# A change to a kernel

A Trainium2 kernel in raw Bass. Each change is traced through the code before it is run; then its result is given, and at the end why.

## The inputs

From the reference program:

~~~python
kernel_name = 'mk_gps_d2_gnn_r16_1d46fa'
~~~

The reference program's inputs, by name, type and shape:

~~~text
x: float32 [3125, 256]
src: int32 [100000]
dst: int32 [100000]
L0_gnn_W_ae: float32 [256, 512]
L0_gnn_b_ae: float32 [512]
L0_gnn_W1: float32 [512, 512]
L0_gnn_b1: float32 [512]
L0_gnn_W2: float32 [512, 256]
L0_gnn_b2: float32 [256]
L0_mix_Wq: float32 [256, 256]
L0_mix_Wkv: float32 [512, 256]
L0_mix_Wproj: float32 [256, 256]
L0_mix_bproj: float32 [256]
L0_ffn_W_gat: float32 [256, 16]
L0_ffn_att_src: float32 [4, 4]
L0_ffn_att_dst: float32 [4, 4]
L0_ffn_b_gat: float32 [16]
L0_ffn_ln_gamma: float32 [16]
L0_ffn_ln_beta: float32 [16]
L0_ffn_W1: float32 [4, 256, 512]
L0_ffn_b1: float32 [4, 512]
L0_ffn_W2: float32 [4, 512, 256]
L0_ffn_b2: float32 [4, 256]
L0_ffn_edge_index: int32 [2, 65536]
L1_gnn_W1: float32 [256, 256]
L1_gnn_W2: float32 [256, 256]
L1_mix_Wqkv: float32 [768, 256]
L1_mix_bqkv: float32 [768]
L1_mix_Wproj: float32 [256, 256]
L1_mix_bproj: float32 [256]
L1_mix_temperature: float32 [1, 8, 1, 1]
L1_ffn_Wr: float32 [256, 8]
L1_ffn_br: float32 [8]
L1_ffn_W1: float32 [8, 256, 256]
L1_ffn_b1: float32 [8, 256]
L1_ffn_g1: float32 [8, 256]
L1_ffn_be1: float32 [8, 256]
L1_ffn_m1: float32 [8, 256]
L1_ffn_v1: float32 [8, 256]
L1_ffn_W2: float32 [8, 256, 256]
L1_ffn_b2: float32 [8, 256]
L1_ffn_g2: float32 [8, 256]
L1_ffn_be2: float32 [8, 256]
L1_ffn_m2: float32 [8, 256]
L1_ffn_v2: float32 [8, 256]
L1_ffn_Wo: float32 [8, 256, 256]
L1_ffn_bo: float32 [8, 256]
~~~

## The kernel

This version passes the check below. Parts that the changes do not touch are left out, as marked.

~~~python
from contextlib import ExitStack, contextmanager
import concourse.bass as bass
from concourse import mybir
ALU = mybir.AluOpType
ACT = mybir.ActivationFunctionType
F32 = mybir.dt.float32
F32R = mybir.dt.float32r
BF16 = mybir.dt.bfloat16
FP16 = mybir.dt.float16
I32 = mybir.dt.int32
I16 = mybir.dt.int16
AX = mybir.AxisListType
RMAX = bass.bass_isa.ReduceOp.max
ds = bass.ds
# ... lines 15 to 17 left out
P = N // T
G = 5
TG = T // G
# ... lines 21 to 27 left out
GW = T * 25
# ... lines 29 to 33 left out
EXACT = 256.0
# ... lines 35 to 38 left out
SLOTS = 128
LISTROWS = ELIST // SLOTS + 125 + 1
LIST2 = LISTROWS * SLOTS
OWNERS = 125
DROPPED = 4095
PIECE = 16
# ... lines 45 to 53 left out
ACCS = 20
# ... lines 55 to 64 left out
X = DH + 1
def graph_kernel(nc, a, out):
    with ExitStack() as top:
# ... lines 68 to 79 left out
        ps = top.enter_context(nc.psum_tensor("ps", [128, 8, 512], F32))
        psflat = ps[:].rearrange("p b n -> p (b n)")
        adjacency = dram("adjacency", (T, 128, N))
        ranges_dram = dram("ranges_dram", (OWNERS, 2))
# ... lines 84 to 97 left out
        many_edges = keep("many_edges", [1, 1], I32)
# ... lines 99 to 166 left out
        code = sorting.enter_context(nc.sbuf_tensor("edge_code", [128, EW], F32))
        with ExitStack() as phase:
            def s(name, shape, dt=F32):
                return phase.enter_context(nc.sbuf_tensor(name, shape, dt))
            neg_group = s("neg_group", [128, OWNERS])
            col_iota = s("col_iota", [128, GW], I16)
            own_ident = s("own_ident", [128, TG, P + 1], BF16)
            loop_blocks = s("loop_blocks", [128, T - 1 + TG * GW], BF16)
            src_low = s("src_low", [128, CHUNKS_PAD])
            edge_key = s("edge_key", [128, CHUNKS_PAD])
            ranges_row = s("ranges_row", [1, OWNERS, 4], I32)
            with ExitStack() as prep, nc.Block() as block:
                def q(name, shape, dt=F32):
                    return prep.enter_context(nc.sbuf_tensor(name, shape, dt))
# ... lines 181 to 196 left out
                ranges_f = q("ranges_f", [1, OWNERS, 2])
                runs_sum = q("runs_sum", [1, OWNERS])
                runs_row = q("runs_row", [1, OWNERS])
# ... lines 200 to 230 left out
                def _(sp):
# ... lines 232 to 246 left out
                    sp.dma_start(ranges_dram, rng[0:OWNERS, :]).then_inc(range_out, 16)
# ... lines 248 to 257 left out
                def _(pool):
# ... lines 259 to 264 left out
                    iota(neg_group[:], [[-4096, OWNERS]], 0, 0)
                    iota(col_iota[:], [[1, GW]], 0, 0)
# ... lines 267 to 274 left out
                    nc.gpsimd.affine_select(out=tri[:], in_=tri[:], compare_op=ALU.is_gt, fill=0.0, base=0,
# ... lines 276 to 279 left out
                    nc.gpsimd.affine_select(out=loop_code[:], in_=loop_code[:], compare_op=ALU.is_gt, fill=0.0, base=N,
# ... lines 281 to 285 left out
                def _(pe):
                    for kind, edge_rows in enumerate((own_in_rows, local_in_rows, val_in_rows)):
                        pe.wait_ge(owned, kind + 1)
                        for i, (b, n) in enumerate(ROW_BLOCKS):
                            last = nc.tensor.transpose(psflat[:, kind * 1024 + b:kind * 1024 + b + n],
# ... lines 291 to 293 left out
                def _(act):
                    act.wait_ge(owned, 1)
                    nc.scalar.activation(row_parts[0][:], own_in_rows[:], ACT.Copy).then_inc(parts_out, 1)
                    for kind, edge_rows in enumerate((high_in_rows, low_in_rows)):
                        act.wait_ge(halved, kind + 1)
                        nc.scalar.activation(row_parts[1 + kind][:], edge_rows[:], ACT.Copy).then_inc(parts_out, 1)
                    for kind, to in enumerate((own_of, local_of)):
                        act.wait_ge(turned, kind + 1)
                        nc.scalar.activation(to[:], psflat[:, kind * 1024:kind * 1024 + EW], ACT.Copy)
                @block.vector
                def _(dve):
                    step = Steps(dve, dve_step)
                    def quotient(out, in_, d):
                        step(nc.vector.tensor_scalar(out, in_, -(d - 1) / 2, 1.0 / d, ALU.add, ALU.mult))
                        step(nc.vector.tensor_scalar(out, out, ROUND, ROUND, ALU.add, ALU.subtract))
                    dve.wait_ge(landed, 96)
                    dve.wait_ge(made, 12)
                    step(nc.vector.memset(own_ident[:], 0.0))
                    for k in range(TG):
                        own_cols = slice(k * OWN, (k + 1) * OWN)
                        step(nc.vector.tensor_copy(own_ident[:, k, own_cols], ident[:, own_cols]))
                    step(nc.vector.tensor_scalar(srcf[:], src_i[:], float(N - 1), None, ALU.min))
                    step(nc.vector.tensor_copy(dstf[:], dst_i[:]))
                    quotient(src_hi[:], srcf[:], P)
                    quotient(dst_hi[:], dstf[:], OWN)
                    step(nc.vector.tensor_scalar(neg_hi[:], dst_hi[:], -1.0, None, ALU.mult))
                    dve.sem_inc(keyed, 1)
                    step(nc.vector.scalar_tensor_tensor(src_low[:], src_hi[:], float(-P), srcf[:], ALU.mult, ALU.add))
                    step(nc.vector.scalar_tensor_tensor(edge_key[:], dstf[:], float(T), src_hi[:], ALU.mult, ALU.add))
                    step(nc.vector.scalar_tensor_tensor(edge_key[:], dst_hi[:], float(4096 - OWN * T), edge_key[:],
                                                        ALU.mult, ALU.add))
                    dve.wait_ge(reduced, 2)
                    step(nc.vector.tensor_scalar(touched[:], chunk_nmin[:], neg_col[:], None, ALU.is_ge))
                    step(nc.vector.scalar_tensor_tensor(touched[:], chunk_max[:], tile_col[:], touched[:],
                                                        ALU.is_ge, ALU.mult))
                    step(nc.vector.scalar_tensor_tensor(work[:], touched[:], -4096.0, chunk_iota[:],
                                                        ALU.mult, ALU.add))
                    step(nc.vector.tensor_reduce(rng[:, 0:1], work[:], AX.X, ALU.min))
                    step(nc.vector.tensor_scalar(rng[:, 0:1], rng[:, 0:1], 4096.0, float(CHUNKS), ALU.add, ALU.min))
                    step(nc.vector.scalar_tensor_tensor(work[:], chunk_iota[:], 1.0, touched[:], ALU.add, ALU.mult))
                    step(nc.vector.tensor_reduce(last[:], work[:], AX.X, ALU.max))
                    step(nc.vector.tensor_tensor(last[:], last[:], rng[:, 0:1], ALU.subtract))
                    step(nc.vector.tensor_scalar(last[:], last[:], 1.0 / RUN, (RUN - 1) / (2.0 * RUN), ALU.mult, ALU.add))
                    step(nc.vector.tensor_scalar(last[:], last[:], ROUND, ROUND, ALU.add, ALU.subtract))
                    step(nc.vector.tensor_scalar(rng[:, 1:2], last[:], 1.0, None, ALU.max))
                    dve.sem_inc(ranged, 1)
                    step(nc.vector.tensor_scalar(esrc[:], esrc_i[:], float(N - 1), None, ALU.min))
                    step(nc.vector.tensor_scalar(edst[:], edst_i[:], float(DROPPED), None, ALU.min))
                    quotient(own_in_rows[:], edst[:], OWN)
                    dve.sem_inc(owned, 1)
                    step(nc.vector.scalar_tensor_tensor(local_in_rows[:], own_in_rows[:], float(-OWN), edst[:],
                                                        ALU.mult, ALU.add))
                    dve.sem_inc(owned, 1)
                    step(nc.vector.tensor_scalar(val_in_rows[:], esrc[:], HERE, None, ALU.add))
                    dve.sem_inc(owned, 1)
                    quotient(high_in_rows[:], edst[:], DST_SPLIT)
                    dve.sem_inc(halved, 1)
                    step(nc.vector.scalar_tensor_tensor(low_in_rows[:], high_in_rows[:], float(-DST_SPLIT), edst[:],
                                                        ALU.mult, ALU.add))
                    dve.sem_inc(halved, 1)
                    dve.wait_ge(turned, 3)
                    dve.wait_ge(loops_marked, 1)
                    step(nc.vector.tensor_copy(code[:], psflat[:, 2048:2048 + EW]))
                    step(nc.vector.tensor_tensor(code[:, 0:LOOP_CHUNKS], code[:, 0:LOOP_CHUNKS], loop_code[:], ALU.add))
                    step(nc.vector.tensor_copy(code_i[:], code[:]))
                    step(nc.vector.tensor_copy(code[:], code_i[:].bitcast(FP16)))
                    step(nc.vector.tensor_scalar(pair_iota[:], part_iota[:], DST_SPLIT - 0.5, float(-DST_SPLIT), ALU.is_ge, ALU.mult))
                    step(nc.vector.tensor_tensor(pair_iota[:], pair_iota[:], part_iota[:], ALU.add))
                    dve.wait_ge(range_in, 16)
                    step(nc.vector.tensor_copy(ranges_row[:, :, 0], ranges_f[:, :, 0]))
                    step(nc.vector.tensor_copy(ranges_row[:, :, 1], ranges_f[:, :, 1]))
                    step(nc.vector.tensor_copy(runs_row[:], ranges_f[:, :, 1]))
                    step(nc.vector.tensor_tensor_scan(runs_sum[:], runs_row[:], runs_row[:], 0.0, ALU.add, ALU.max))
                    step(nc.vector.tensor_tensor(ranges_row[:, :, 2], runs_sum[:], runs_row[:], ALU.subtract))
                    step(nc.vector.tensor_copy(ranges_row[:, :, 3], runs_sum[:]))
            with ExitStack() as build, nc.Block() as block:
                def q(name, shape, dt=F32):
                    return build.enter_context(nc.sbuf_tensor(name, shape, dt))
                hot_src = q("hot_src", [128, RUN, P + 1], BF16)
                hot_key = q("hot_key", [128, RUN, GW], BF16)
                group_key = q("group_key", [128, TG, CHUNKS_PAD])
                counts = q("counts", [128, TG, GW])
                degree_part = q("degree_part", [T, N])
                degree_row = q("degree_row", [T, P])
                deg_sqrt = q("deg_sqrt", [P, T])
                apart_sq = q("src_apart_sq", [128, P], BF16)
                over = q("pair_over", [128, OWNERS])
                over_bias = q("pair_over_bias", [128, 1])
                over_junk = q("pair_over_junk", [128, TG, GW], BF16)
                deg_most = q("deg_most", [128, 1])
                deg_all = q("deg_all", [128, 1])
                most_ready = sem("deg_most_ready")
                most_reduced = sem("deg_most_reduced")
                prepared = sem("counts_zeroed")
                hot_ready = sem("hot_ready")
                keys_made = sem("group_keys_made")
                keys_used = sem("group_keys_used")
                squared = sem("src_squared")
                act_hot_ready = sem("act_hot_ready")
                hot_used = sem("hot_used")
                group_out = sem("group_out")
                stored = [sem(f"adj_stored{k}") for k in range(TG)]
                parts_in = sem("degree_parts")
# ... lines 397 to 404 stand in the diff
                        ranges_row[0:1, ds(group, 1), :].rearrange("a g n -> a (g n)"), engines=[engine])
                    return (nc.s_assert_within(values[0], 0, CHUNKS, skip_runtime_bounds_check_because=why),
                            nc.s_assert_within(values[1], 1, CHUNKS // RUN + 1, skip_runtime_bounds_check_because=why),
                            values[2] & 0xFFFF,
                            values[3] & 0xFFFF)
                @block.gpsimd
                def _(pool):
                    with pool.Fori(0, T) as tile:
                        for k in range(TG):
                            group = tile * TG + k
                            first, runs, _, _ = ranges_of(mybir.EngineType.Pool, group)
                            alone(pool, keys_used, group + 1)
                            with pool.Fori(0, runs) as i:
                                chunk = nc.s_assert_within(
                                    first + i * RUN, 0, CHUNKS_PAD - RUN, skip_runtime_bounds_check_because=(
                                        "a group's runs end with its last chunk, or a run after the first"))
                                nc.gpsimd.tensor_tensor(group_key[:, k, ds(chunk, RUN)], edge_key[:, ds(chunk, RUN)],
                                                        neg_group[:, ds(group, 1)].to_broadcast([128, RUN]), ALU.add).then_inc(keys_made, 1)
                    pool.wait_ge(most_ready, 2)
                    nc.gpsimd.partition_all_reduce(deg_all[:], deg_most[:], 128, RMAX).then_inc(most_reduced, 1)
                @block.vector
                def _(dve):
                    dve.sem_inc(keys_used, TG - 1)
                    nc.vector.memset(counts[:], 0.0).then_inc(prepared, 1)
                    nc.vector.memset(hot_src[:], 1.0).then_inc(prepared, 1)
                    nc.vector.memset(over_bias[:], -EXACT).then_inc(prepared, 1)
                    dve.wait_ge(prepared, 3)
                    with dve.Fori(0, T) as tile:
                        for k in range(TG):
                            group = tile * TG + k
                            first, runs, before, _ = ranges_of(mybir.EngineType.DVE, group)
                            with dve.Fori(0, runs) as i:
                                for j in range(RUN):
                                    chunk = nc.s_assert_within(
                                        first + i * RUN + j, 0, CHUNKS_PAD - 1, skip_runtime_bounds_check_because=(
                                            "a group's runs end with its last chunk, or a run after the first"))
                                    n = before + i
                                    dve.wait_ge(hot_used, n * RUN + (j + 1))
                                    if j < RUN - 1:
                                        nc.vector.tensor_scalar(hot_src[:, j, 0:P], col_iota[:, 0:P],
                                                                src_low[:, ds(chunk, 1)], None, ALU.is_equal)
                                    if j == 0:
                                        dve.wait_ge(keys_made, n + 1)
                                    nc.vector.tensor_scalar(hot_key[:, j, :], col_iota[:], group_key[:, k, ds(chunk, 1)],
                                                            None, ALU.is_equal).then_inc(hot_ready, 1)
                            alone(dve, hot_ready, before * RUN + 1)
                            dve.sem_inc(keys_used, 1)
                    dve.wait_ge(parts_in, 16)
                    nc.vector.tensor_reduce(degree_row[:], degree_part[:].rearrange("t (d s) -> t d s", s=T), AX.X,
                                            ALU.add).then_inc(parts_summed, 1)
                    dve.wait_ge(sqrt_ready, 1)
                    nc.vector.reciprocal(dinv[:], deg_sqrt[:])
                    nc.vector.memset(deg_most[:], 0.0).then_inc(most_ready, 1)
                    dve.wait_ge(most_ready, 1)
                    nc.vector.tensor_reduce(deg_most[0:P, :], over[0:P, :], AX.X, ALU.max).then_inc(most_ready, 1)
                    dve.wait_ge(most_reduced, 1)
                    nc.vector.tensor_scalar(many_edges[:], deg_all[0:1, :], 0.0, None, ALU.is_gt)
                @block.tensor
                def _(pe):
                    pe.sem_inc(hot_used, RUN)
                    with pe.Fori(0, T) as tile:
# ... lines 466 to 474 stand in the diff
                            with pe.Fori(0, runs) as i:
                                for j in range(RUN):
# ... lines 477 to 483 stand in the diff
                    pe.wait_ge(parts_summed, 1)
                    nc.tensor.transpose(ps[0:P, 7, 0:T], degree_row[:], ident[0:T, 0:T]).then_inc(deg_ready, 1)
                @block.scalar
                def _(act):
                    act.dma_start(xres[:], a["x"].rearrange("(t p) c -> p t c", p=P)).then_inc(x_landed, 16)
                    act.wait_ge(prepared, 3)
                    act.sem_inc(group_out, TG)
                    for k in range(TG):
                        act.sem_inc(stored[k], 16)
                    def make_sources(group):
                        first, runs, before, upto = ranges_of(mybir.EngineType.Activation, group)
                        with act.Fori(0, runs) as i:
                            act.wait_ge(act_hot_ready, before + i + 1)
                            chunk = nc.s_assert_within(
                                first + i * RUN + (RUN - 1), 0, CHUNKS_PAD - 1, skip_runtime_bounds_check_because=(
                                    "a group's runs end with its last chunk, or a run after the first"))
                            nc.scalar.activation(apart_sq[:], col_iota[:, 0:P], ACT.Square,
                                                 bias=src_low[:, ds(chunk, 1)], scale=-1.0).then_inc(squared, 1)
                            act.wait_ge(squared, before + i + 1)
                            act.wait_ge(hot_used, (before + i) * RUN + RUN)
                            nc.scalar.activation(hot_src[:, RUN - 1, 0:P], apart_sq[:], ACT.Relu,
                                                 bias=ones[:, 0:1], scale=-1.0).then_inc(act_hot_ready, 1)
                        return upto
                    def take_out(tile, k, upto):
                        group = tile * TG + k
# ... lines 509 to 518 stand in the diff
                    with act.Fori(0, T - 1) as tile:
                        for k in range(TG):
                            make_sources(tile * TG + k + 1)
                            _, _, _, upto = ranges_of(mybir.EngineType.Activation, tile * TG + k)
                            take_out(tile, k, upto)
                    for k in range(TG):
                        if k < TG - 1:
                            make_sources((T - 1) * TG + k + 1)
                        _, _, _, upto = ranges_of(mybir.EngineType.Activation, (T - 1) * TG + k)
                        take_out(T - 1, k, upto)
                    act.wait_ge(deg_ready, 1)
                    nc.scalar.activation(deg_sqrt[:], ps[0:P, 7, 0:T], ACT.Sqrt, bias=ones[0:P, 0:1]).then_inc(sqrt_ready, 1)
                @block.sync
                def _(sp):
                    with sp.Fori(0, T) as tile:
                        for k in range(TG):
                            alone(sp, group_out, tile * TG + (k + TG + 1))
                            sp.dma_start(adjacency[ds(tile, 1), :, k * GW:(k + 1) * GW].rearrange("a p n -> (a p) n"),
                                         counts[:, k, :]).then_inc(stored[k], 16)
                    for k in range(TG):
                        sp.wait_ge(stored[k], T * 16 + 16)
                    sp.dma_start(degree_part[:], adjacency[:, P, :]).then_inc(parts_in, 16)
                    sp.wait_ge(parts_in, 16)
        class FoldedWeights:
            def __init__(self, w, b, stack, flat):
                self.w, self.b = w, b
                self.w_ae = flat[:, 0:2 * HID].rearrange("p (c n) -> p c n", c=2)
                self.w_aeT = flat[:, 2 * HID:4 * HID].rearrange("p (k n) -> p k n", k=4)
                self.w1 = flat[:, 4 * HID:8 * HID].rearrange("p (k n) -> p k n", k=4)
                self.b_ae = stack.enter_context(nc.sbuf_tensor("b_ae", [128, 4], F32))
                self.landed = sem("fold_landed")
                self.turned = sem("fold_turned")
                self.turned_out = sem("fold_turned_out")
                self.folded = sem("folded")
                self.folded_out = sem("folded_out")
            def load(self, sp):
                with nc.allow_non_contiguous_dma(reason="biases as columns"):
                    for dst, src in ((self.w_ae, weight(a["L0_gnn_W_ae"])), (self.b_ae, column_chunks("L0_gnn_b_ae")),
                                     (self.w1, weight(a["L0_gnn_W1"]))):
                        sp.dma_start(dst[:], src).then_inc(self.landed, 16)
            def tensor(self, pe):
                pe.wait_ge(self.landed, 48)
                for c in range(2):
                    for k in range(4):
                        last = nc.tensor.transpose(ps[:, 5 + c, k * 128:(k + 1) * 128],
                                                   self.w_ae[:, c, k * 128:(k + 1) * 128], ident[:])
                    last.then_inc(self.turned, 1)
                pe.wait_ge(self.turned_out, 2)
                for c in range(2):
                    for k in range(4):
                        last = nc.tensor.matmul(ps[:, 5 + c, :], self.w_aeT[:, k, c * 128:(c + 1) * 128], self.w1[:, k, :],
                                                start=(k == 0), stop=(k == 3))
                    last.then_inc(self.folded, 1)
                for k in range(4):
                    last = nc.tensor.matmul(ps[0:1, 7, :], self.b_ae[:, k:k + 1], self.w1[:, k, :], start=(k == 0),
                                            stop=(k == 3))
                last.then_inc(self.folded, 1)
            def evict(self, act):
                for c in range(2):
                    act.wait_ge(self.turned, c + 1)
                    nc.scalar.activation(self.w_aeT[:, :, c * 128:(c + 1) * 128],
                                         ps[:, 5 + c, :].rearrange("p (k n) -> p k n", k=4),
                                         ACT.Copy).then_inc(self.turned_out, 1)
                for c in range(2):
                    act.wait_ge(self.folded, c + 1)
                    nc.scalar.activation(self.w[:, c, :], ps[:, 5 + c, :], ACT.Copy).then_inc(self.folded_out, 1)
                act.wait_ge(self.folded, 3)
                nc.scalar.activation(self.b[:], ps[0:1, 7, :], ACT.Copy).then_inc(self.folded_out, 1)
        with sorting, nc.Block() as block:
            def q(name, shape, dt=F32):
                return sorting.enter_context(nc.sbuf_tensor(name, shape, dt))
            own_in = [q(f"own_in{i}", [128, PIECE * 128], BF16) for i in range(2)]
            pair_in = [q(f"pair_in{i}", [128, PIECE * 128], BF16) for i in range(2)]
# ... lines 592 to 795 left out
            def _(act):
                folded.evict(act)
                with act.Fori(0, PIECES // 2) as two:
                    for i in range(2):
                        piece = two * 2 + i
                        alone(act, counted, piece + 3)
                        nc.scalar.activation(chunk_counts[:, 0:OWN, ds(piece * PIECE, PIECE)],
                                             ps[:, 4 + i, 0:PIECE * OWN].rearrange("p (c d) -> p d c", d=OWN),
                                             ACT.Copy).then_inc(counts_out, 1)
                for f in range(OWN // FIVE):
                    act.wait_ge(scanned, f + 1)
                    nc.scalar.activation(upto_hi[:, f * FIVE:(f + 1) * FIVE, :].rearrange("p d c -> p (d c)"),
                                         upto[f % 2][:], ACT.Copy).then_inc(hi_out, 1)
                def take_same(piece, i, four):
                    alone(act, matched, piece * 4 + (four + 9))
                    nc.scalar.activation(same[i][:, four * 4:four * 4 + 4, :].rearrange("p c e -> p (c e)"),
                                         ps[:, four, :], ACT.Relu, bias=minus1[:]).then_inc(same_out, 1)
                def make_slots(piece, i, four):
                    act.wait_ge(act_slots, piece * (PIECE // 2) + (PIECE + four * 2))
                    for k in range(2):
                        c = four * 4 + 2 * k + 1
                        nc.scalar.activation(slot_sq[:, k, :], row_iota[:, 0:SLOTS], ACT.Square, bias=slot_of[i][:, c:c + 1],
                                             scale=-1.0).then_inc(slots_squared, 1)
                    for k in range(2):
# ... lines 820 to 822 left out
                        nc.scalar.activation(slot_hot[:, c % RING, :], slot_sq[:, k, :], ACT.Relu,
                                             bias=code[:, ds(piece * PIECE + c, 1)],
# ... lines 825 to 849 left out
                nc.scalar.activation(list_codes, psflat[:, 6 * 512:6 * 512 + LISTROWS], ACT.Copy).then_inc(codes_out, 1)
                act.wait_ge(list_back, 1)
                whole = LISTROWS // 128
                nc.scalar.activation(list_turned[:, 0:whole, :].rearrange("p r s -> p (r s)"), psflat[:, 0:whole * 128],
                                     ACT.Copy).then_inc(list_back_out, 1)
                nc.scalar.activation(list_turned[0:LISTROWS % 128, whole, :], psflat[0:LISTROWS % 128, whole * 128:whole * 128 + 128],
                                     ACT.Copy).then_inc(list_back_out, 1)
            @block.vector
            def _(dve):
# ... lines 859 to 880 left out
                step(nc.vector.tensor_scalar(drop[:], own_of[:], OWNERS - 0.5, float(2 * LISTROWS), ALU.is_ge, ALU.mult))
# ... lines 882 to 892 left out
                for f in range(OWN // FIVE):
# ... lines 894 to 897 left out
                    step(nc.vector.tensor_copy(ends2[0:OWNERS, f * FIVE:(f + 1) * FIVE],
                                               upto[f % 2][0:OWNERS, :].rearrange("p (d c) -> p d c", c=EW)[:, :, EW - 1]))
# ... lines 900 to 905 left out
                step(nc.vector.tensor_copy(blocks2[0:OWNERS, :], blocks[0:OWNERS, :]))
# ... lines 907 to 909 left out
                step(nc.vector.tensor_copy(start2[0:OWNERS, :], ps[0:OWNERS, 3, 0:1]))
# ... lines 911 to 925 left out
                def pick(piece, i):
# ... lines 927 to 932 left out
                    step(nc.vector.tensor_reduce(pos[i][:], picked[:], AX.X, ALU.add))
# ... lines 934 to 997 left out
        def layer_norm(tag, xnT, parts=None, spill=False, pool_program=None, load=None):
            with ExitStack() as phase, nc.Block() as block:
# ... lines 1000 to 1081 left out
                def _(act):
# ... lines 1083 to 1085 left out
                    for t in range(T + 1 if parts else 0):
                        if t < T:
                            act.wait_ge(xs_ready, t + 1)
                            nc.scalar.activation(third(0, t), xs[:, t % TG, :], ACT.Copy,
                                                 scale=dinv[:, t:t + 1]).then_inc(first_out, 1)
                            nc.scalar.activation(scaled(t), xs[:, t % TG, :], ACT.Copy,
                                                 scale=dinv[:, t:t + 1]).then_inc(whole_out, 1)
                        if t >= 1:
                            b = t - 1
                            act.wait_ge(left_out, b + 1)
                            nc.scalar.activation(third(1, b), parts.left[:, b % TG, :],
                                                 ACT.Copy).then_inc(second_out, 1)
                            act.wait_ge(transposed, b + (TG + 1))
                            nc.scalar.activation(xnT[:, :, b * P:(b + 1) * P],
                                                 ps[:, b % TG, 0:2 * P].rearrange("p (c n) -> p c n", c=2),
                                                 ACT.Copy).then_inc(copied, 1)
                    if not parts:
                        with act.Fori(0, G) as g:
                            for j in range(TG):
                                t = g * TG + j
                                alone(act, transposed, t + (TG + 1))
                                nc.scalar.activation(xnT[:, :, ds(t * P, P)],
                                                     ps[:, j, 0:2 * P].rearrange("p (c n) -> p c n", c=2),
                                                     ACT.Copy).then_inc(copied, 1)
# ... lines 1110 to 1129 left out
        def aggregate_feed(tag, phase, parts, ahead, given=()):
# ... lines 1131 to 1156 left out
            def begin(pe):
                pe.sem_inc(summed, TG)
                pe.wait_ge(padded, count)
                return pe.value_load(many_edges[0:1, 0:1], min_val=0, max_val=1)
# ... lines 1161 to 1181 left out
        def aggregate_and_transpose(tag, parts, aggT, sT, ahead):
            width = C + 1
            with ExitStack() as phase, nc.Block() as block:
# ... lines 1185 to 1203 left out
                def _(act):
                    act.sem_inc(taken, TG)
                    with act.Fori(0, G) as g:
                        for j in range(TG):
                            t = g * TG + j
                            alone(act, summed, t + (TG + 1))
                            nc.scalar.activation(rowsb[:, j, 0:width], ps[0:P, j, 0:width], ACT.Copy,
# ... lines 1211 to 1262 left out
        with ExitStack() as layer:
# ... lines 1264 to 1266 left out
            with ExitStack() as conv:
# ... lines 1268 to 1276 left out
                with ExitStack() as phase, nc.Block() as block:
# ... lines 1278 to 1318 left out
                    def _(act):
                        act.wait_ge(landed, 32)
                        act.sem_inc(piece_out, 2)
                        with act.Fori(0, G) as g:
                            piece = 0
                            for first, n in HALVES:
                                for m in range(4):
                                    act.wait_ge(piece_done, g * 8 + (piece + 1))
                                    nc.scalar.activation(h1T[:, m, first:first + n], ps[:, piece % 2, 0:n], ACT.Sigmoid,
                                                         bias=b1[:, m:m + 1]).then_inc(piece_out, 1)
# ... lines 1329 to 1378 left out
            with ExitStack() as mix:
# ... lines 1380 to 1383 left out
                with ExitStack() as phase, nc.Block() as block:
# ... lines 1385 to 1406 left out
                    prepared = sem("mix0_prepared")
# ... lines 1408 to 1453 left out
                    def _(act):
                        with act.Fori(0, G) as g:
                            piece = 0
                            for first, n in HALVES:
                                for m in range(2):
                                    act.wait_ge(q_done, g * 4 + (piece + 1))
                                    nc.scalar.activation(neg[:, piece, 0:n], ps[:, piece % 2, 0:n], ACT.Relu,
# ... lines 1461 to 1465 left out
                            for j in range(TG):
                                act.wait_ge(kv_done, g * TG + (j + 1))
                                nc.scalar.activation(kneg[:, j, :], ps[0:P, KV_BANK[j], 0:C], ACT.Relu,
                                                     scale=-1.0).then_inc(kv_step, 1)
                                nc.scalar.activation(vx[:, j, 0:C], ps[0:P, KV_BANK[j], C:2 * C],
                                                     ACT.Copy).then_inc(kv_step, 1)
# ... lines 1472 to 1576 left out
        with ExitStack() as layer:
# ... lines 1578 to 1588 left out
            with ExitStack() as phase, nc.Block() as block:
# ... lines 1590 to 1633 left out
                def _(act):
                    act.sem_inc(piece_out, 2)
                    with act.Fori(0, G) as g:
                        for half, (first, n) in enumerate(HALVES):
                            act.wait_ge(piece_done, g * 2 + (half + 1))
                            nc.scalar.activation(hT[:, first:first + n], ps[0:16, half, 0:n],
                                                 ACT.Copy).then_inc(piece_out, 1)
                @block.vector
                def _(dve):
# ... lines 1643 to 1652 left out
                    for side in range(2):
                        step(nc.vector.tensor_tensor(prod[:], table[:, :, 0:16],
                                                     att[:, side:side + 1, :].to_broadcast([P, T, 16]), ALU.mult))
                        step(nc.vector.tensor_reduce(table[:, :, 16 + 4 * side:20 + 4 * side],
                                                     prod[:].rearrange("p t (h e) -> p t h e", e=4), AX.X, ALU.add))
# ... lines 1658 to 1665 left out
                    for out, in_ in zip(by_tiers(0), in_tiers(table)):
                        step(nc.vector.tensor_copy(out, in_))
                    for out, in_, part in zip(in_tiers(left), in_tiers(table), by_tiers(0)):
                        step(nc.vector.tensor_tensor(out, in_, part, ALU.subtract))
                    for out, in_ in zip(by_tiers(1), in_tiers(left)):
                        step(nc.vector.tensor_copy(out, in_))
                    for out, in_, part in zip(by_tiers(2), in_tiers(left), by_tiers(1)):
                        step(nc.vector.tensor_tensor(out, in_, part, ALU.subtract))
            with ExitStack() as routed:
                sums_got = routed.enter_context(nc.sbuf_tensor("sums_got", [128, OWN, ACCS], F32))
                with ExitStack() as phase, nc.Block() as block:
# ... lines 1677 to 1683 left out
                    over = s("over", [128, 1])
# ... lines 1685 to 1720 left out
                    sums = s("gsums", [128, ACCS, SLOTS + 1])
# ... lines 1722 to 1746 left out
                    def ask(dve, step):
                        step(nc.vector.tensor_tensor(over[:], block_f[:], blocks2[:], ALU.is_ge))
                        step(nc.vector.tensor_tensor(row_f[:], start2[:], block_f[:], ALU.add))
                        step(nc.vector.scalar_tensor_tensor(row_f[:], over[:], float(2 * LISTROWS), row_f[:],
# ... lines 1751 to 1779 left out
                    def choose(dve, step, b, q, two, i):
                        for k, (first, many) in enumerate(TRIPLES):
# ... lines 1782 to 1788 left out
                            step(nc.vector.tensor_reduce(fetched[:, q, at, :], chosen[:, 0:many, :, :], AX.X, ALU.add))
# ... lines 1790 to 1801 left out
                    def sum_up(dve, step, b, q, whole_blocks):
                        step(nc.vector.tensor_tensor(over[:], block_g[:], blocks2[:], ALU.is_ge))
                        step(nc.vector.tensor_tensor(row_out_f[:], start2[:], block_g[:], ALU.add))
                        step(nc.vector.scalar_tensor_tensor(row_out_f[:], over[:], float(2 * LISTROWS), row_out_f[:],
# ... lines 1806 to 1836 left out
                        for n in range(ACCS):
                            h = n // 4 if n < 16 else n - 16
                            term = terms[:, n, :] if n < 16 else weight_in[:, h, :]
                            step(nc.vector.tensor_tensor_scan(sums[:, n, 1:SLOTS + 1], decay[:, h, :], term,
                                                              sums[:, n, 0:1], ALU.mult, ALU.add))
                        step(nc.vector.tensor_copy(sums[:, :, 0:1], sums[:, :, SLOTS:SLOTS + 1]))
                        dve.wait_ge(out_stored, b * 16 + 16)
                        step(nc.vector.tensor_copy(row_out_i[:], row_out_f[:]))
                        step(nc.vector.tensor_copy(sums_out[:], sums[:, :, 1:SLOTS + 1].rearrange("p n s -> p s n")))
                        dve.sem_inc(out_ready, 1)
                    @block.vector
                    def _(dve):
# ... lines 1849 to 1871 left out
                        clear((sums, 0.0), (sums_out, 0.0), (row_out_f, float(2 * LISTROWS)))
# ... lines 1873 to 2065 left out
                    def _(act):
# ... lines 2067 to 2075 left out
                        def expert(e, start, stop):
                            with act.Fori(start, stop) as g:
                                piece = 0
                                for first, n in HALVES:
                                    for m in range(4):
                                        alone(act, piece_done, g * 8 + (e * (8 * G) + piece + 1))
                                        nc.scalar.activation(hT[:, m, first:first + n], ps[:, piece % 2, 0:n], ACT.Gelu,
                                                             bias=b1[:, e:e + 1, m]).then_inc(piece_out, 1)
                                        piece += 1
                                for j in range(TG):
                                    alone(act, rows_stored[j], g * 16 + (e * (16 * G) + 16))
                                    alone(act, rows_done, g * TG + (e * T + j + 1))
                                    nc.scalar.activation(rows_y[:, j, :], ps[0:P, Y_BANK[j], 0:C],
                                                         ACT.Copy).then_inc(rows_out, 1)
                        def keep_key(b):
                            alone(act, key_back, b + 2)
                            alone(act, key_stored, b * 16 + 16)
                            nc.scalar.activation(key_turned[:], ps[0:TURNED, 7, 0:128], ACT.Copy).then_inc(key_out, 1)
# ... lines 2094 to 2115 left out
                with ExitStack() as own, nc.Block() as gates_block:
                    def q(name, shape, dt=F32):
                        return own.enter_context(nc.sbuf_tensor(name, shape, dt))
# ... lines 2119 to 2162 left out
                    def _(dve):
# ... lines 2164 to 2175 left out
                        step(nc.vector.tensor_reduce(mean[:], feat[:], AX.X, ALU.add))
# ... lines 2177 to 2179 left out
                        step(nc.vector.tensor_reduce(gvar[:], dev[:], AX.X, ALU.add))
# ... lines 2181 to 2187 left out
                        step(nc.vector.tensor_reduce(marks[:], feat[:].rearrange("p d (h e) -> p d e h", e=4), AX.X, ALU.add))
# ... lines 2189 to 2196 left out
                        step(nc.vector.tensor_reduce(best[:], marks[:], AX.X, ALU.max))
# ... lines 2198 to 2202 left out
                        step(nc.vector.tensor_reduce(best[:], odds[:], AX.X, ALU.add))
# ... lines 2204 to 2230 left out
        with ExitStack() as layer:
# ... lines 2232 to 2238 left out
            with ExitStack() as conv:
                aggT = conv.enter_context(nc.sbuf_tensor("aggT1", [128, 2, N], F32))
                aggregate_parts_and_transpose("agg1a", parts, aggT, ahead_a)
                with ExitStack() as phase, nc.Block() as block:
# ... lines 2243 to 2280 left out
                    def _(act):
                        act.sem_inc(piece_out, 2)
                        with act.Fori(0, G) as g:
                            piece = 0
                            for first, n in HALVES:
                                for m in range(2):
                                    act.wait_ge(piece_done, g * 4 + (piece + 1))
                                    nc.scalar.activation(hT[:, m, first:first + n], ps[:, piece % 2, 0:n],
                                                         ACT.Relu).then_inc(piece_out, 1)
# ... lines 2290 to 2319 left out
            with ExitStack() as mix:
# ... lines 2321 to 2337 left out
                with ExitStack() as phase, nc.Block() as block:
# ... lines 2339 to 2396 left out
                    def _(pool):
# ... lines 2398 to 2408 left out
                        for n, (col, group, factor) in enumerate(((0, 0, 0.5), (1, 0, 0.5), (1, 1, QS ** 2), (2, 2, 0.5),
                                                                  (2, 3, QS ** 2))):
                            nc.gpsimd.memset(factors[group * DH:(group + 1) * DH, col:col + 1],
# ... lines 2412 to 2487 left out
                    def _(act):
                        with act.Fori(0, G) as g:
                            for j in range(TG):
# ... lines 2491 to 2494 left out
                                nc.scalar.activation(v1[:, j, :, 1:X],
                                                     ps[0:P, 5 + j % 2 * 2, 0:C].rearrange("p (h e) -> p h e", h=HEADS),
                                                     ACT.Copy)
                                for heads, groups in ((slice(0, 6), slice(0, 2)), (slice(6, HEADS), slice(2, 3))):
                                    two = (heads.stop - heads.start) // (groups.stop - groups.start)
                                    last = nc.scalar.activation(
                                        v_apart[:, j, groups, :].rearrange("p a (b w) -> p a b w", w=4 * X)[:, :, 0:two, 1:X],
                                        ps[0:P, 5 + j % 2 * 2, heads.start * DH:heads.stop * DH].rearrange(
                                            "p (a b e) -> p a b e", b=two, e=DH), ACT.Copy)
# ... lines 2504 to 2509 left out
                        for bank, many in enumerate((3, 3, 3, 2)):
                            nc.scalar.activation(kv_rows[0:many * X, bank, :], ps[0:many * X, bank, :],
                                                 ACT.Copy).then_inc(kv_rows_out, 1)
                        nc.scalar.activation(value_sum[:], ps[0:P, 7, 0:HEADS * X], ACT.Copy, scale=QS ** 4 / N)
                        act.wait_ge(kv_turned, 1)
                        for h in range(3):
                            to, sums = kv_of_head(h)
                            nc.scalar.activation(to[:, 0, :], sums[:, 0, :], ACT.Copy, scale=factors[:, 0:1])
                            nc.scalar.activation(to[:, 1:4, :], sums[:, 1:4, :], ACT.Copy, scale=1.0 / N)
                        act.wait_ge(kv_turned, 4)
                        for two in range(HEADS // 2):
                            for h in range(2):
                                nc.scalar.activation(scores_kv[:, two, (8 + h) * X:(9 + h) * X],
                                                     ps[:, 0, (2 * two + h) * X:(2 * two + h + 1) * X], ACT.Copy,
                                                     scale=factors[:, 1 + h:2 + h])
                    @block.vector
                    def _(dve):
# ... lines 2527 to 2545 left out
                        with step.loop(G, 6 * TG) as g:
                            for j in range(TG):
                                t = g * TG + j
                                dve.wait_ge(sq_ready, t + 1)
                                nc.vector.tensor_reduce(ss[:, j, :], sq[:].rearrange("p (h d) -> p h d", d=DH),
                                                        AX.X, ALU.add).then_inc(ss_ready, 1)
# ... lines 2552 to 2572 left out
                        for h in range(3, HEADS):
                            dve.wait_ge(kv_turned, h // 3 + 1)
                            to, sums = kv_of_head(h)
                            nc.vector.tensor_scalar(to[:, 0, :], sums[:, 0, :], factors[:, 0:1], None, ALU.mult)
                            nc.vector.tensor_scalar(to[:, 1:4, :], sums[:, 1:4, :], 1.0 / N, None, ALU.mult)
                with ExitStack() as phase, nc.Block() as block:
# ... lines 2579 to 2647 left out
                    def _(act):
                        act.sem_inc(phiT_out, 3)
                        with act.Fori(0, G) as g:
                            for i in range(TG * FOURS):
                                alone(act, turned, g * (TG * FOURS) + (i + 1 + 5 * FOURS))
                                alone(act, used, g * (TG * FOURS) + (i + 1))
                                nc.scalar.activation(phiT[:, i % 3, :, :].rearrange("p k n -> p (k n)"),
                                                     ps[:, i % 3, 0:4 * P], ACT.Copy).then_inc(phiT_out, 1)
                    @block.vector
                    def _(dve):
# ... lines 2658 to 2679 left out
                        def group(g, last):
# ... lines 2681 to 2687 left out
                        with step.loop(G - 1, 2 * TG) as g:
                            group(g, False)
                        group(G - 1, True)
                with ExitStack() as phase, nc.Block() as block:
# ... lines 2692 to 2736 left out
                    def _(act):
                        act.sem_inc(attT_out, 2)
                        with act.Fori(0, G) as g:
                            for j in range(TG):
                                act.wait_ge(turned, g * TG + (j + TG + 1))
                                nc.scalar.activation(attT[:, j, :, :].rearrange("p c n -> p (c n)"), ps[:, j % 3, 0:2 * P],
                                                     ACT.Copy).then_inc(attT_out, 1)
# ... lines 2744 to 2762 left out
        with ExitStack() as layer:
# ... lines 2764 to 2766 left out
            norm_shift = layer.enter_context(nc.sbuf_tensor("norm_shift", [128, 2, EXPERTS1, 2], F32))
# ... lines 2768 to 2786 left out
            with ExitStack() as phase, nc.Block() as block:
# ... lines 2788 to 2806 left out
                def _(sp):
                    for buf, name in zip(f_first, ("W1", "W2", "Wo")):
# ... lines 2809 to 2827 left out
                def _(act):
# ... lines 2829 to 2832 left out
                    with act.Fori(0, G) as g:
                        for half, (first, n) in enumerate(HALVES):
                            act.wait_ge(piece_done, g * 2 + (half + 1))
                            nc.scalar.activation(logitT[:, first:first + n], ps[0:EXPERTS1, half, 0:n], ACT.Identity,
                                                 bias=br[:, 0:1]).then_inc(piece_out, 1)
# ... lines 2838 to 2840 left out
                def _(dve):
# ... lines 2842 to 2861 left out
                    step(nc.vector.tensor_reduce(best[:], logits[:], AX.X, ALU.max))
# ... lines 2863 to 2865 left out
                    step(nc.vector.tensor_reduce(total[:], odds[:], AX.X, ALU.add))
                    step(nc.vector.reciprocal(best[:], total[:]))
                    step(nc.vector.tensor_tensor(shares[:], odds[:], of_node(best[:]), ALU.mult))
            with ExitStack() as phase, nc.Block() as block:
                def s(name, shape, dt=F32):
                    return phase.enter_context(nc.sbuf_tensor(name, shape, dt))
                w1, w2, wo = ([first, s(f"{n}_1", [128, 2, C])] for n, first in zip(("f1", "f2", "fo"), f_first))
# ... lines 2873 to 2933 left out
                def _(act):
                    act.sem_inc(piece_out, 2)
                    with act.Fori(0, EXPERTS1) as e:
                        with act.Fori(0, G) as g:
                            piece = 0
                            for stage, hT in enumerate((h1T, h2T)):
                                for first, n in HALVES:
                                    for m in range(2):
                                        alone(act, piece_done, e * (8 * G) + g * 8 + (piece + 1))
                                        nc.scalar.activation(hT[:, m, first:first + n], ps[:, piece % 2, 0:n], ACT.Relu,
                                                             scale=norm_scale[:, stage, ds(e, 1), m],
                                                             bias=norm_shift[:, stage, ds(e, 1), m]).then_inc(piece_out, 1)
# ... lines 2946 to 2994 left out
~~~

## The check

Each version is built for the chip and then run in the instruction-level simulator with its race detector on. The run must end, and the outputs must be finite and agree with the reference within bounds. A version can fail by a data race, a semaphore race, a deadlock, NaN or inf, wrong values, a read of memory that it has not written, or a refusal by the build. The simulator fills memory that was never written with NaN and refuses most reads of bytes that still belong to an earlier tile.

## Change 1, to the kernel above

~~~diff
--- before.py
+++ after.py
@@ -397,8 +397,10 @@
                 parts_summed = sem("degree_summed")
                 deg_ready = sem("deg_ready")
                 sqrt_ready = sem("sqrt_ready")
-                SUM_BANK = (0, 2, 4, 0, 2)
-                SUM_BACK = (2, 2, 5, 3, 3)
+                SUM_AT = (0, GW, 2 * GW, 3 * GW, 5 * 512)
+                def in_banks(k):
+                    cuts = [0] + [n - SUM_AT[k] for n in range(0, 4096, 512) if SUM_AT[k] < n < SUM_AT[k] + GW] + [GW]
+                    return list(zip(cuts[:-1], cuts[1:]))
                 def ranges_of(engine, group):
                     why = "the ranges were clamped when they were made"
                     _, values = nc.values_load_multi_w_load_instructions(
@@ -466,9 +468,9 @@
                         for k in range(TG):
                             group = tile * TG + k
                             _, runs, before, _ = ranges_of(mybir.EngineType.PE, group)
-                            sums = psflat[0:P + 1, SUM_BANK[k] * 512:SUM_BANK[k] * 512 + GW]
-                            pe.wait_ge(group_out, group + (TG + 1 - SUM_BACK[k]))
-                            for b, e in ((0, 512), (512, GW)):
+                            sums = psflat[0:P + 1, SUM_AT[k]:SUM_AT[k] + GW]
+                            pe.wait_ge(group_out, group + 1)
+                            for b, e in in_banks(k):
                                 nc.tensor.matmul(sums[:, b:e], own_ident[0:P, k, :],
                                                  loop_blocks[0:P, ds(tile * -1 + (T - 1 + k * GW + b), e - b)],
                                                  start=True, stop=True, skip_group_check=True)
@@ -477,7 +479,7 @@
                                     pe.wait_ge(hot_ready, (before + i) * RUN + (j + 1))
                                     if j == RUN - 1:
                                         pe.wait_ge(act_hot_ready, before + i + 2)
-                                    for b, e in ((0, 512), (512, GW)):
+                                    for b, e in in_banks(k):
                                         last = nc.tensor.matmul(sums[:, b:e], hot_src[:, j, :], hot_key[:, j, b:e],
                                                                 start=False, stop=True, skip_group_check=True)
                                     last.then_inc(hot_used, 1)
@@ -509,10 +511,10 @@
                         act.wait_ge(stored[k], tile * 16 + 16)
                         alone(act, hot_used, upto * RUN + RUN)
                         nc.scalar.activation(over_junk[0:P, k, :],
-                                             psflat[0:P, SUM_BANK[k] * 512:SUM_BANK[k] * 512 + GW],
+                                             psflat[0:P, SUM_AT[k]:SUM_AT[k] + GW],
                                              ACT.Relu, bias=over_bias[0:P, :], accum_out=over[0:P, ds(group, 1)])
                         nc.scalar.activation(counts[0:P + 1, k, :],
-                                             psflat[0:P + 1, SUM_BANK[k] * 512:SUM_BANK[k] * 512 + GW],
+                                             psflat[0:P + 1, SUM_AT[k]:SUM_AT[k] + GW],
                                              ACT.Copy).then_inc(group_out, 1)
                     act.sem_inc(act_hot_ready, 1)
                     make_sources(0)
~~~

### Trace

1. The diff, hunk by hunk.
- Hunk 1: `SUM_BANK`/`SUM_BACK` are replaced by `SUM_AT = (0, GW, 2*GW, 3*GW, 5*512)` and `in_banks(k)`, which cuts a group's range at multiples of 512 columns.
- Hunk 2: PE's `sums` starts at `SUM_AT[k]`. The wait on `group_out` becomes `group + 1`. The `start=True` matmuls run over `in_banks(k)`.
- Hunk 3: the accumulating matmuls run over `in_banks(k)`. `hot_used` stays on the last one.
- Hunk 4: ScalarE's two reads in `take_out` use `SUM_AT[k]`.

2. Constants. The lines for `N`, `T` and `RUN` are left out. `OWNERS = 125` is the number of groups, and `group = tile * TG + k` runs over T·TG = T·T/5 values, so T = 25 and TG = 5. This agrees with the five-entry tuples. GW = 25·25 = 625. `adjacency` has N columns in five blocks of GW, so N = 3125 and P = 125; P + 1 = 126 partitions touch all four quadrants.

3. Ranges and pieces in fp32 columns of `psflat`, 512 per bank.
- k=0: [0, 625), pieces (0,512), (512,625), banks 0 and 1.
- k=1: [625, 1250), cut at 1024, pieces (0,399), (399,625), banks 1 and 2.
- k=2: [1250, 1875), cut at 1536, pieces (0,286), (286,625), banks 2 and 3.
- k=3: [1875, 2500), cut at 2048, pieces (0,173), (173,625), banks 3 and 4.
- k=4: [2560, 3185), cut at 3072, pieces (0,512), (512,625), banks 5 and 6.

Each piece lies in one bank and has at most 512 columns. The ranges are byte-disjoint and end below bank 7 (column 3584), which the `degree_row` transpose uses. Shared banks: bank 1 (k=0, k=1), bank 2 (k=1, k=2), bank 3 (k=2, k=3).

4. Operand bounds. `loop_blocks[..., ds(tile * -1 + (T - 1 + k * GW + b), e - b)]`: the smallest start is 0 (tile 24, k=0); the largest end is 24 + 2500 + 625 = 3149 (tile 0, k=4), equal to the width T − 1 + TG·GW = 3149. The pieces together cover the same 625 columns of `loop_blocks` and `hot_key` as before. ScalarE reads 625 fp32 columns of PSUM into `counts`, and every one was written by a `start=True` matmul of that group, so no unwritten byte is read.

5. Does the new wait protect reuse of the same bytes? `act.sem_inc(group_out, TG)` sets 5, and each `take_out` copy adds 1, so after the copy of group h the value is h + 6. PE at group g waits for g + 1, which needs h ≥ g − 5. Groups 0 to 4 need 1 to 5 and are met by the initial 5. Group 5 needs 6, the copy of group 0, which has the same k and the same bytes. Group 62 needs 63, the copy of group 57. Group 124 needs 125, the copy of group 119. The increment sits on the second of the two reading activations, and the Trainium skill ("PSUM — Partial Sum Buffer") gives ScalarE's queue as strict FIFO. Same-byte reuse is closed by `pe.wait_ge(group_out, group + 1)`.

6. Does a `start=True` matmul spoil a neighbour's accumulation? Group 1's first piece clears the written-bits of all of bank 1, including group 0's columns 512 to 624. The same page says this clears bits and leaves data, and that matmuls start and complete in program order. All matmuls of group 0 precede group 1's in the PE stream, so group 0's sums are final. Group 1's two `start=True` matmuls go to banks 1 and 2, and its `start=False` matmuls find their own bits set. When group 5 returns to banks 0 and 1 it opens with `start=True` again; group 1's finished data in columns 625 to 1023 stays. Values are therefore unaffected by the bits.

7. Is PE's write of group 1 into bank 1 ordered against ScalarE's read of group 0 from bank 1?
- ScalarE: `take_out(0, 0, upto)` waits on `stored[0]` ≥ 16 and `hot_used` ≥ upto·RUN + RUN, meaning group 0's matmuls are complete. It then reads `psflat[0:P, 0:625]` and `psflat[0:P + 1, 0:625]`, banks 0 and 1.
- PE: after group 0's last matmul it waits on `group_out` ≥ 2, already met by the initial 5. It issues at once the `start=True` matmul to columns 625 to 1023, bank 1, partitions 0 to 125.
- The following accumulating matmuls wait on `hot_ready` and `act_hot_ready`. `hot_ready` comes from DVE, which waits on `hot_used` and `keys_made`, neither raised by `take_out`. `act_hot_ready` for group 1 comes from `make_sources(tile * TG + k + 1)`, which ScalarE runs before `take_out(tile, k, upto)`.
- In `make_sources(1)`, trip i waits on `hot_used` ≥ (before + i)·RUN + RUN, so the last trip waits only for the previous run's matmuls. The last run's `j == RUN - 1` matmuls are released by the very Relu that stands directly before `take_out(0, 0)` in ScalarE's stream.

So PE's final matmuls of group 1 (piece (0,399), bank 1) become ready at the moment ScalarE begins reading bank 1, with no semaphore between them in either direction. In the old code group 1 used banks 2 and 3 while group 0 was read from 0 and 1, and `SUM_BACK` counted back to the last user of each whole bank pair. The PSUM page states that a TensorE write and a ScalarE read on one bank and quadrant collide even at disjoint columns, and that the guard has to be by bank. The unordered pair exists from groups 0 and 1, and recurs on bank 2 (groups 1, 2) and bank 3 (groups 2, 3) in every tile. At group 5, PE rewrites bank 1 after only the copy of group 0, while the read of group 1 in bank 1 is likewise unguarded.

8. Semaphores and progress. The new threshold g + 1 is at or below each old one (g + 4, g + 4, g + 1, g + 3, g + 3), so PE waits less and no cycle is added. `group_out` is incremented only from ScalarE: the opening `sem_inc` and then the in-order copies, one at a time. The body of `alone` is left out. SP's threshold tile·5 + k + 6 on `group_out` is unchanged and still names the copy of group tile·5 + k. Each `j` still ends in one `hot_used` increment, so those counts hold.

9. Weighing. Bounds, bank limits, written-bits and same-byte reuse close in steps 3 to 6, and step 8 finds no deadlock. The one fault is step 7: a PE write and a ScalarE read of bank 1, unordered on every schedule and first met at groups 0 and 1. The bytes are disjoint, so a detector that went only by address would let it through with correct values; the check lists PSUM bank conflicts as races, so the forecast is a data race on bank 1.

Verdict before the run: it fails with a data race (chance of passing: 17 in 100).

### Result

The version failed with a data race.

~~~text
PsumBankConflict: PSUM bank conflict (core 0): Activation READ(ps) and the earlier PE WRITE(ps) both use PSUM bank 1, partitions 0-31, and nothing orders them: the earlier instruction is PE instruction #222 and engine Activation is only synchronized with PE instructions through #219.
Prior Instruction I-1187 :  PE Matmult wait:S[hot_ready]>=R[PE_tmp_1184] out=[dt.float32@ps_set+625:[[4096, 126], [1, 399]]] in=[dt.bfloat16@hot_key_set+625:[[2500, 128], [1, 399]], dt.bfloat16@hot_src_set+126:[[504, 128], [1, 126]]] start_tensor_calc=False stop_tensor_calc=True tile_size=(128, 128) tile_position=(0, 0) 
Current Instruction I-1550 : ACT Activation out=[dt.bfloat16@pair_over_junk_set:[[3125, 125], [1, 625]], dt.float32@pair_over_set:R[Activation_tmp_1548][[125, 125], [1, 1]]] in=[dt.float32@ps_set:[[4096, 125], [1, 625]], dt.float32@pair_over_bias_set:[[1, 125], [1, 1]], 1, 0] func=ActivationFunctionType.Relu 
~~~

## Trying a fix

Step 7 found it: `ps_set+625`, 399 columns, is group 1's first piece; PE #222 and ScalarE's read of group 0 share bank 1, synchronized only through #219. Since `make_sources(g + 1)` precedes `take_out(g)`, waiting on group g could deadlock; bank sharers must stand two groups apart, guarded by bank.

~~~diff
--- before.py
+++ after.py
@@ -398,5 +398,6 @@
                 deg_ready = sem("deg_ready")
                 sqrt_ready = sem("sqrt_ready")
-                SUM_AT = (0, GW, 2 * GW, 3 * GW, 5 * 512)
+                SUM_AT = (0, 2 * GW, 5 * 512, GW, 3 * GW)
+                SUM_BACK = (2, 2, 5, 2, 3)
                 def in_banks(k):
                     cuts = [0] + [n - SUM_AT[k] for n in range(0, 4096, 512) if SUM_AT[k] < n < SUM_AT[k] + GW] + [GW]
@@ -470,5 +471,5 @@
                             _, runs, before, _ = ranges_of(mybir.EngineType.PE, group)
                             sums = psflat[0:P + 1, SUM_AT[k]:SUM_AT[k] + GW]
-                            pe.wait_ge(group_out, group + 1)
+                            pe.wait_ge(group_out, group + (TG + 1 - SUM_BACK[k]))
                             for b, e in in_banks(k):
                                 nc.tensor.matmul(sums[:, b:e], own_ident[0:P, k, :],
~~~

The five groups now use banks 0-1, 2-3, 5-6, 1-2 and 3-4, so cyclic neighbours share none. The latest earlier sharer lies 2, 2, 5, 2 and 3 groups back, and copy h leaves `group_out` at h + 6, the waited value. A distance of two keeps `take_out(g - 2)` ahead of `make_sources(g)`, so no cycle arises. Ranges stay disjoint, below bank 7. The main remaining risk is a left-out helper's ordering, and it is small. Chance of passing: 93 in 100.

The patched version passed the check.

The run confirms the permuted `SUM_AT` and the bank-based `SUM_BACK` together; neither was run alone, and the patched version was not run on a chip. They cure the fault and keep the packing and `in_banks`. At k = 3 the opening matmuls wait for the copy two groups back, where the original counted back three. The possible deadlock named in the cause was not run. No other printed place needs mending.

## Why change 1 failed

The deciding rule comes from the Trainium skill ("PSUM — Partial Sum Buffer"): two engines on one bank and quadrant collide even at disjoint columns. A chip would be harmed where they overlap, with `PSUM_COLLISION` and wrong reads (not run). Before the change, whole bank pairs `SUM_BANK = (0, 2, 4, 0, 2)` kept neighbours apart, and `SUM_BACK = (2, 2, 5, 3, 3)` made PE wait for the pair's last reader.

The trace in hindsight. Step 7 decided it, with the write of piece (0,399) against the read of group 0. The last sentence of step 7 is false: the read of group 1 is ordered before group 5's write of bank 1, because PE has by then waited on `act_hot_ready` for the Relu of `make_sources(3)`, which follows `take_out(0, 1, upto)` in ScalarE's in-order stream. Step 9 also says that the check lists PSUM bank conflicts as races, which the printed check does not state; only the result shows it. The result settles the doubt in step 9: for an unordered pair of two engines in PSUM the detector goes by bank and quadrant, so their disjoint bytes do not pass. Steps 2 and 8 rested on left-out lines (`N`, `T`, the body of `alone`); the message's 625, 3125, 125 and 126 agree with the inferred constants. The further conflicts named in step 7 (banks 2 and 3) appear in no message. The patched version still splits banks 1, 2 and 3 between two groups each, but those groups are at least two apart and PE waits for the earlier one's copy.

To carry over. When a change moves or packs matmul outputs in PSUM, list the banks each group touches and check that something orders every PE write against another engine's read or write of the same bank and 32-partition quadrant. A wait that counts back to the last user of the same bytes does not by itself cover a neighbour in that bank.
